# A change to a kernel

A Trainium2 kernel in raw Bass. Each change is traced through the code before it is run; then its result is given, and at the end why.

## The inputs

The reference program's inputs, by name, type and shape:

~~~text
L0_attn_x: float32 [1, 1024, 256]
L0_attn_Wq: float32 [16, 256, 16]
L0_attn_bq: float32 [16, 16]
L0_attn_Wk: float32 [16, 256, 16]
L0_attn_bk: float32 [16, 16]
L0_attn_Wv: float32 [16, 256, 16]
L0_attn_bv: float32 [16, 16]
L0_attn_Wo: float32 [256, 256]
L0_attn_bo: float32 [256]
L0_ffn_router_w: float32 [32, 256]
L0_ffn_router_b: float32 [32]
L0_ffn_gate_w: float32 [32, 192, 256]
L0_ffn_up_w: float32 [32, 192, 256]
L0_ffn_down_w: float32 [32, 256, 192]
L0_ffn_shared_gate_w: float32 [192, 256]
L0_ffn_shared_up_w: float32 [192, 256]
L0_ffn_shared_down_w: float32 [256, 192]
L1_attn_wq: float32 [256, 256]
L1_attn_wk: float32 [256, 256]
L1_attn_wv: float32 [256, 256]
L1_attn_wo: float32 [256, 256]
L1_ffn_w_norm: float32 [256]
L1_ffn_w_router: float32 [256, 32]
L1_ffn_w_gate: float32 [32, 256, 176]
L1_ffn_w_up: float32 [32, 256, 176]
L1_ffn_w_down: float32 [32, 176, 256]
L1_ffn_sw_gate: float32 [256, 704]
L1_ffn_sw_up: float32 [256, 704]
L1_ffn_sw_down: float32 [704, 256]
L1_ffn_w_shared_gate: float32 [256, 1]
~~~

## The kernel

This version passes the check below. Parts that the changes do not touch are left out, as marked.

~~~python
import numpy as np
import concourse.bass as bass
from concourse import mybir
from contextlib import ExitStack
F32 = mybir.dt.float32
BF16 = mybir.dt.bfloat16
I32 = mybir.dt.int32
U32 = mybir.dt.uint32
ALU = mybir.AluOpType
ACT = mybir.ActivationFunctionType
AX = mybir.AxisListType
P = 128
T = 1024
NT = T // P
D = 256
KD = D // P
H = 16
DH = D // H
HG = 4
NG = H // HG
CH = 512
NC = T // CH
TPC = CH // P
E = 32
K = 4
# ... lines 26 to 32 left out
Q_PARTS = (0, 0, 0, 1, 1, 1, 2)
K_PARTS = (0, 1, 2, 0, 1, 2, 0)
# ... lines 35 to 38 left out
KQ = NPROD * DH
NSH = 2
KX = KQ + NSH
GP = HG * DH
INTER = (192, 176)
SHARED = (192, 704)
HALF = P // 2
FULL = 1
SFULL = tuple(w // P for w in SHARED)
# ... lines 48 to 50 left out
TILES = (64, 32)
NROWT = K * T // P
NTILE = (NROWT + E - 1, E)
E0 = (0, NTILE[0])
NR = (E, E + 1)
RING = 4
ROW_RING = 8
OUT_RING = 4
LAG = RING - 1
# ... lines 60 to 63 left out
QT = NT // QUARTERS
ON_PE = ((2, 3, 6, 7), (6, 7))
def uses(g, ring):
    return g // ring + 1
# ... lines 68 to 75 left out
RANKS, LISTS = 0, 1
# ... lines 77 to 99 left out
RB = 3
# ... lines 101 to 114 left out
    later = [x for g, c in PHASES[NC:] for x in maxima(g, c)]
# ... lines 116 to 157 left out
DVE_PARTS = ((0, 0), (0, 1))
POOL_PARTS = ((1, 0), (1, 1))
# ... lines 160 to 174 left out
    def step(self, ins):
        self.n += 1
        ins.then_inc(self.sem, 1)
    def wait(self, back=0):
        self.eng.wait_ge(self.sem, self.n - back)
    def until(self, n):
        self.eng.wait_ge(self.sem, n)
    def link(self, ins):
        self.step(ins)
        self.wait()
def build(nc, a, out):
    ctx = ExitStack()
    with ctx:
        sems = {}
        def S(name):
            if name not in sems:
                sems[name] = ctx.enter_context(nc.semaphore(name))
            return sems[name]
# ... lines 193 to 205 left out
        def sb(name, shape, dt=F32):
            return ctx.enter_context(nc.sbuf_tensor(name, shape, dt))
# ... lines 208 to 212 left out
        hb = sb("hb", [P, NT, D])
# ... lines 214 to 216 left out
        before = sb("before", [P, P], BF16)
        ones = sb("ones", [P, P], BF16)
# ... lines 219 to 233 left out
        V = sb("V", [P, NT, H, 32])
        w_sgu = sb("w_sgu", [P, KD, 2 * SHARED[1]])
# ... lines 236 to 239 left out
        QA = sb("QA", [P, H, T], BF16)
        KA = sb("KA", [P, H, T], BF16)
        X = sb("X", [P, 10240])
# ... lines 243 to 275 left out
        def gate_diag(x, k):
            n = (K * x + k) * P
            return diags[0][:, n:n + P] if x < PARTS else diags[1][:, k * P:(k + 1) * P]
        eact = X[:, 2048:3072].rearrange("p (r n) -> p r n", r=RING)
        esilu = X[:, 3072:4096].rearrange("p (r n) -> p r n", r=RING)
# ... lines 281 to 288 stand in the diff
        w_ex = KAf[:, 0:ROW_RING * EW].rearrange("p (r n) -> p r n", r=ROW_RING)
        w_rest = X[:, 6144:6144 + ROW_RING // 2 * D].rearrange("p (r n) -> p r n", r=ROW_RING // 2)
# ... lines 291 to 295 left out
        lane = sb("lane", [P, 1])
        token = [sb(f"token{L}", [P, TILES[L]], I32) for L in range(2)]
        row_of_slot = [sb(f"row_of_slot{L}", [P, NROWT], I32) for L in range(2)]
        row_limit = sb("row_limit", [P, 1])
        spare_row = sb("spare_row", [P, TILES[0]])
        token_less = X[:, 7168:7168 + TILES[0]]
        filler = X[:, 7232:7232 + TILES[0]]
        token_rows_i = X[:, 7424:7424 + TILES[0]].bitcast(I32)
# ... lines 304 to 332 stand in the diff
        tix = sb("tix", [P, NT, 8], U32)
        picked = sb("picked", [P, NT, E], BF16)
        gate = sb("gate", [P, NT, K])
        gall = sb("gall", [P, NT, E])
        minus, minus_up = gall[:, :, 0:8], gall[:, :, 8:16]
        gsum = sb("gsum", [P, NT])
        sgate = sb("sgate", [P, NT])
        cnt = sb("cnt", [E, 1])
# ... lines 341 to 348 left out
        texp_i = X[0:1, 7552:7552 + TILES[0]].bitcast(I32)
        ps = ctx.enter_context(nc.psum_tensor("ps", [P, 8, CH], F32))
        block = ctx.enter_context(nc.Block())
        @block.sync
        def _(sp):
# ... lines 354 to 362 left out
            def row_of(dst, name, sem):
                n = dst.shape[1]
                sp.dma_start(dst[:, :], a[name].rearrange("(o n) -> o n", o=1).broadcast_to([P, n])).then_inc(sem, 16)
            def expert_constants(L):
# ... lines 367 to 369 left out
                sp.dma_start(w_sgu[:, :, 0:n], a[f"sgu{L}"]).then_inc(S("w_shared"), 16)
# ... lines 371 to 380 left out
            sp.dma_start(bias_qkv[:, :, :], a["bqkv"]).then_inc(S("bias_qkv"), 16)
            for L in range(2):
                if L == 1:
                    sp.wait_ge(S("unit0"), UNIT_NO["proj", 1, 1] + 1)
                    attention_weights(1)
                if L == 0:
                    sp.wait_ge(S("consts"), 1)
                for x in range(NSH):
                    sp.dma_start(KA[KQ + x:KQ + x + 1, :, :], ones[:, :]).then_inc(S("k_ones"), 16)
                for m in range(KD):
                    for e in range(2):
                        g = 2 * m + e
                        for j, part in COPY_ORDER[m]:
                            dst, those = ((QA, Q_PARTS), (KA, K_PARTS))[j]
# ... lines 395 to 448 left out
                if L == 0:
                    rows_out(1)
                    sp.wait_ge(S("segments"), 1)
                def weights_in(i):
                    g = E0[L] + i
                    e = expert_of(i)
                    if i >= ROW_RING:
                        sp.wait_ge(S("e_down"), g - ROW_RING + 1)
# ... lines 457 to 461 left out
                    elif i >= ROW_RING:
                        sp.wait_ge(S("e_down"), g - ROW_RING + 2)
# ... lines 464 to 470 left out
                            rows_out(n)
                    even = weights_in(i)
# ... lines 473 to 485 stand in the diff
                    for n in range(NC if k == K - 1 else 1):
                        w = NT // (NC if k == K - 1 else 1)
                        sp.dma_start(dst[:, n * w:(n + 1) * w, :],
# ... lines 489 to 496 left out
        def _(pool):
# ... lines 498 to 501 left out
            ch.step(pool.memset(row_limit[:, :], float(T)))
            ch.step(pool.memset(spare_row[:, :], float(2 * T)))
            for t in (identf, identb, mask_q):
# ... lines 505 to 512 stand in the diff
            ch.step(pool.iota(iota_t[:, :], pattern=[[1, TILES[0]]], base=0, channel_multiplier=0,
                              allow_small_or_imprecise_dtypes=True))
            ch.step(pool.iota(iota_p[:, :], pattern=[[1, P]], base=0, channel_multiplier=0,
                              allow_small_or_imprecise_dtypes=True))
            ch.wait()
# ... lines 518 to 521 left out
            for t in (identf, identb):
                ch.step(pool.affine_select(out=t[:, :], in_=t[:, :], compare_op=ALU.not_equal, fill=1.0,
                                           base=0, pattern=[[-1, P]], channel_multiplier=1))
            ch.step(pool.affine_select(out=mask_q[:, :], in_=mask_q[:, :], compare_op=ALU.is_ge, fill=-BIG,
# ... lines 526 to 536 stand in the diff
            for L in range(2):
                if L == 1:
                    pool.wait_ge(S("e_down"), NTILE[0])
# ... lines 540 to 555 left out
                for st, (_, _, c, b) in enumerate(STEPS):
# ... lines 557 to 566 left out
                    pool.affine_select(out=block_p, in_=block_p, compare_op=ALU.is_ge, fill=0.0, base=0,
                                       pattern=[[0, HG], [1, P]], channel_multiplier=-1).then_inc(S(f"masked{L}"), 1)
                pool.wait_ge(S(f"unit{L}"), UNIT_NO["proj", 1, 1] + 1)
                f = SFULL[L]
                if L == 0:
                    pool.memset(ones_f, 1.0).then_inc(S("zero_rest"), 1)
                    pool.wait_ge(S("zero_rest"), 1)
                pool.memset(acts[L][HALF:P, f * T:(f + 1) * T], 0.0).then_inc(S("zero_rest"), 1)
                pool.memset(w_sdn[HALF:P, f, :], 0.0).then_inc(S("zero_rest"), 1)
                for x in range(2):
                    no = HALF * (1 - x)
                    pool.memset(eact[no:no + HALF, x::2, P:2 * P], 0.0).then_inc(S("zero_rest"), 1)
                def rows_in(i):
# ... lines 580 to 582 left out
                    pool.indirect_dma_start(
                        out=rows[:, g % ROW_RING, :], out_offset=None, in_=token_rows[L],
                        in_offset=bass.IndirectOffsetOnAxis(ap=row_of_slot[L][:, i:i + 1], axis=0),
# ... lines 586 to 591 stand in the diff
                        in_=erows[:, g % OUT_RING, :], in_offset=None,
                        bounds_check=K * T + SPARE * TILES[0] - 1, oob_is_err=False)\
# ... lines 594 to 626 stand in the diff
            pe.wait_ge(S("consts"), 1)
            def turn_out(tag, n):
                return S("xT_act" if n == 0 else "xT_dve"), turned(tag) + KD
            def transposes(src, ready):
                for n in range(NC):
                    pe.wait_ge(*ready[n])
                    for k in range(KD):
                        for i in range(TPC):
                            mm = pe.transpose(ps[:, KD * n + k, i * P:(i + 1) * P],
                                              src[:, TPC * n + i, k * P:(k + 1) * P], identf[:, :])
                        mm.then_inc(S("turned"), 1)
            for L in range(2):
# ... lines 639 to 819 left out
                if L == 0:
                    for j in range(NT):
                        mm = pe.matmul(ps[0:E, LISTS, 0:1], picked[:, j, :], ones[:, 0:1], start=(j == 0), stop=(j == NT - 1))
                    mm.then_inc(S("counts"), 1)
                for i in range(NT):
                    for j in range(i + 1):
                        mm = pe.matmul(ps[:, RANKS, i * E:(i + 1) * E], (ones if j < i else before)[:, :],
                                       picked[:, j, :], start=(j == 0), stop=(j == i))
                mm.then_inc(S(f"ranks{L}"), 1)
                if L == 0:
# ... lines 830 to 841 stand in the diff
                def list_tokens():
                    wide = 2 * NROWT
                    parts = token_parts
                    for q in range(QUARTERS):
# ... lines 846 to 848 left out
                        for i in range(QT * q, QT * (q + 1)):
                            for k in range(K):
                                mm = pe.matmul(ps[:, LISTS, 2 * P:2 * P + wide], at_place[:, i, k, :],
                                               parts[:, i, k, :, :].rearrange("p a n -> p (a n)"),
                                               start=(i == 0 and k == 0), stop=(i == NT - 1 and k == K - 1))
                    mm.then_inc(S("token_ps"), 1)
                actv = acts[L][:, 0:nsc * T].rearrange("p (c t) -> p c t", c=nsc)
                def shared_down(i):
# ... lines 857 to 859 left out
                    for j in range(nsc):
                        mm = pe.matmul(ps[:, shared_bank(L, i), 0:D], actv[:, j, i * P:(i + 1) * P], w_sdn[:, j, :],
                                       start=(j == 0), stop=(j == nsc - 1))
                    mm.then_inc(S("sh_down"), 1)
# ... lines 864 to 870 stand in the diff
                    for i in range(NT):
                        shared_down(i)
# ... lines 873 to 882 left out
                def e_transpose(i):
                    g = NROWT * L + i
                    r = g % ROW_RING
                    pe.wait_ge(S(f"rows_{r}"), 16 * uses(g, ROW_RING))
                    if g >= 2:
                        pe.wait_ge(S("rowsT"), g - 1)
                    for k in range(KD):
                        mm = pe.transpose(ps[:, g % 2, k * P:(k + 1) * P], rows[:, r, k * P:(k + 1) * P], identf[:, :])
                    mm.then_inc(S("e_tr"), 1)
# ... lines 892 to 905 stand in the diff
                    for m in range(UPC):
                        for k in range(KD):
                            col = (k * UPC + m) * P
                            mm = pe.matmul(ps[:, 2 + g % RING, m * P:(m + 1) * P], w_ex[:, r, col:col + P],
                                           rowsT_all[:, k, bass.ds(at, P)] if L == 0 else rowsT(L, i)[:, k, :],
                                           start=(k == 0), stop=(k == KD - 1))
                    mm.then_inc(S("e_up"), 1)
                def e_down(i):
                    g = E0[L] + i
                    r = g % ROW_RING
# ... lines 916 to 923 stand in the diff
                                   start=False, stop=True)
                    mm.then_inc(S("e_down"), 1)
                pe.wait_ge(S("dest_done"), L + 1)
                pe.wait_ge(S(f"s_act{L}"), nsc * NC)
                if L == 0:
                    pe.wait_ge(S("segments"), 1)
                places_of = {}
# ... lines 931 to 935 left out
                for i in range(NTILE[L] + LAG):
                    if i < NTILE[L]:
                        load_place(i + 1)
                        while turned_to <= min(turn_before(i), NROWT - 1):
                            e_transpose(turned_to)
                            turned_to += 1
# ... lines 942 to 949 stand in the diff
                        e_down(i - LAG)
                for i in range(TPC if L == 1 else NT, NT):
                    shared_down(i)
                if L == 0:
                    for x, i in enumerate(ON_PE[0]):
                        pe.matmul(ps[:, 2 + x, 0:D], identf[:, :], shout[:, i, :], start=True, stop=False)
                for k in range(K):
                    pe.wait_ge(S("gate_diag"), K * len(ON_PE[0]) * L + len(ON_PE[L]) * (k + 1))
# ... lines 958 to 964 stand in the diff
        @block.scalar
        def _(act):
            for L in range(2):
                def xT_copy():
                    for k in range(KD):
                        act.wait_ge(S("turned"), NC * turned(f"a{L}") + k + 1)
                        nc.scalar.activation(xT[:, k, 0:CH], ps[:, k, :], ACT.Copy).then_inc(S("xT_act"), 1)
                def turn_copy(x):
                    n = UNIT_NO[x]
                    act.wait_ge(S(f"unit{L}"), n + 1)
                    if L == 0 and x[0] == "yT":
                        ins = nc.scalar.activation(xT[:, 0, CH:T], ps[:, n % RB, :], ACT.Identity, bias=bias_qkv[:, 2, 0:1])
                    else:
                        ins = nc.scalar.activation(xT[:, 0, CH:T], ps[:, n % RB, :], ACT.Copy)
                    ins.then_inc(S(f"turn_act{L}"), 1)
# ... lines 980 to 982 left out
                if L == 1:
                    act.wait_ge(S("summed0"), 1)
                    act.wait_ge(S("planes_ps"), len(ON_PE[0]))
                    nc.scalar.activation(V[:, :, :, DH + 1:].rearrange("p t h d -> p (t h) d"),
                                         empty[:, 0:1].rearrange("p (a b) -> p a b", a=1)
                                         .broadcast_to([P, NT * H, 32 - DH - 1]), ACT.Copy).then_inc(S("v_pad"), 1)
# ... lines 989 to 1094 left out
                def shared_silu(u):
# ... lines 1096 to 1101 left out
                    else:
                        ins = nc.scalar.activation(ssilu[HALF:HALF + srest, q % 2, :], ps[0:srest, up_bank(L, u, 0), :],
                                                   ACT.Silu)
                    ins.then_inc(S("s_silu"), 1)
                def token_hi():
# ... lines 1107 to 1110 left out
                    for i in range(NT):
                        for k in range(K):
                            ins = nc.scalar.activation(parts[:, i, k, 0, :], (in_tile if L == 0 else onehot)[:, i, k, :],
                                                       ACT.Copy, scale=float(i * P + (k - K) * T))
                        ins.then_inc(S("token_hi"), 1)
# ... lines 1116 to 1119 left out
                if L == 0:
                    norm(TPC, xn[:, TPC, 0:D], xres[:, TPC, :])
                    norm(TPC + 1, xn[:, TPC + 1, 0:D], xres[:, TPC + 1, :])
# ... lines 1123 to 1129 stand in the diff
                    for i in range(TPC, NT):
                        norm(i, hb[:, i, :], xres[:, i, :])
# ... lines 1132 to 1136 left out
                    nc.scalar.activation(sgate[:, :], lg[:, :, E], ACT.Tanh, scale=0.5).then_inc(S("sgate"), 1)
# ... lines 1138 to 1184 left out
        def _(dve):
# ... lines 1186 to 1231 left out
            for L in range(2):
# ... lines 1233 to 1324 left out
                def add_output(c):
                    t0, t1 = TPC * c, TPC * (c + 1)
                    scales(t0, t1)
                    def stats_in(i):
                        ins = v.bn_stats(stats[:, i, :], xres[:, i, :])
                        if i % 2 == 1:
                            ins.then_inc(S(f"unit_out{L}"), 1)
# ... lines 1332 to 1343 left out
                def pick(c):
                    t0, t1 = TPC * c, TPC * (c + 1)
                    tiles = range(t0, t1)
                    dve.wait_ge(*out_of(("logits", c, 0)))
                    for i in tiles:
                        ch.step(v.max(top[:, i, :], lg[:, i, 0:E]))
                    ch.wait()
                    for i in tiles:
# ... lines 1352 to 1364 stand in the diff
                                        ALU.add).then_inc(S(f"picked{L}"), 1)
                def out_of(x):
# ... lines 1367 to 1434 left out
                    shared_mult(3)
                    shared_mult(5)
# ... lines 1437 to 1447 stand in the diff
                         .then_inc(S("less_top1"), 1)
                def gates():
                    dve.wait_ge(S(f"gate_exp{L}"), 1 + L)
                    ch.link(v.tensor_reduce(gsum[:, :], gate[:, :, :] if L == 0 else gall[:, :, :], AX.X, ALU.add))
                    ch.link(v.reciprocal(gsum[:, :], gsum[:, :]))
                    if L == 0:
                        ch.link(v.tensor_scalar(gsum[:, :], gsum[:, :], 1.8, None, ALU.mult))
                    v.tensor_tensor(xn[:, :, GATES_AT:W], gate[:, :, :],
                                    gsum[:, :].rearrange("p (t o) -> p t o", o=1).broadcast_to([P, NT, K]), ALU.mult)\
                     .then_inc(S("gates"), 1)
                    dve.wait_ge(S("gates"), L + 1)
# ... lines 1459 to 1465 stand in the diff
                    ch.step(v.tensor_scalar(sgate[:, :], sgate[:, :], 1.0, 0.5, ALU.add, ALU.mult))
                dve.wait_ge(S(f"ranks{L}"), 1)
# ... lines 1468 to 1478 stand in the diff
                    ch.step(v.tensor_scalar(dest[:, :, :], rank, CAP - 0.5, SKIP, ALU.is_gt, ALU.mult))
                    ch.link(v.tensor_scalar(tbeg[:, :], iota_e[:, :], -float(CAP), None, ALU.mult))
                    ch.link(v.tensor_tensor(dest[:, :, :], dest[:, :, :], rank, ALU.add))
                    ins = v.tensor_tensor(dest[:, :, :], dest[:, :, :],
                                          tbeg[:, :].rearrange("p (o e) -> p o e", o=1).broadcast_to([P, NT, E]), ALU.add)
                ins.then_inc(S("dest_done"), 1)
# ... lines 1485 to 1490 left out
                def token_lo(q):
                    those = slice(QT * q, QT * (q + 1))
                    v.tensor_scalar(parts[:, those, :, 1, :], (in_tile if L == 0 else onehot)[:, those, :, :],
                                    lane[:, 0:1], None, ALU.mult).then_inc(S("token_lo"), 1)
                def at_places(q):
                    for i in range(QT * q, QT * (q + 1)):
                        for k in range(K):
                            ins = v.tensor_scalar(at_place[:, i, k, :], iota_p[:, :], place[:, i, k:k + 1], None, ALU.is_equal)
                    ins.then_inc(S("at_place"), 1)
                def tokens():
                    n = NROWT
                    less, fill, token_row = token_less[:, 0:n], filler[:, 0:n], token_rows_i[:, 0:n]
                    dve.wait_ge(S("token_ps"), L + 1)
                    ch.link(v.tensor_copy(fill, ps[:, LISTS, 2 * P + n:2 * P + 2 * n]))
                    v.tensor_tensor(less, ps[:, LISTS, 2 * P:2 * P + n], fill, ALU.add).then_inc(S("less"), 1)
                    dve.wait_ge(S("less"), L + 1)
                    if L == 0:
                        ch.link(v.tensor_scalar(token_row, less, float(K * T), None, ALU.add))
                        v.tensor_scalar(row_of_slot[0][:, :], token_row, T - 1, None, ALU.bitwise_and).then_inc(S("tokens"), 1)
                    else:
# ... lines 1511 to 1550 stand in the diff
                    ch.link(v.tensor_scalar(tile_i, slot_i, 7, None, ALU.arith_shift_right))
                    ch.step(v.tensor_copy(place, place_i))
                    ch.link(v.tensor_copy(tile_no, tile_i))
                    v.tensor_tensor(in_tile, iota_t[:, 0:NROWT].rearrange("p (a b n) -> p a b n", a=1, b=1)
                                    .broadcast_to([P, NT, K, NROWT]),
                                    tile_no.rearrange("p t (k o) -> p t k o", o=1).broadcast_to([P, NT, K, NROWT]),
                                    ALU.is_equal).then_inc(S("in_tile"), 1)
# ... lines 1558 to 1567 left out
                else:
# ... lines 1569 to 1579 left out
                    def gated(tiles):
                        for i in tiles:
                            dve.wait_ge(S("sh_down"), NT + i + 1)
                            v.scalar_tensor_tensor(shout[:, i, :], ps[:, shared_bank(L, i), 0:D], sgate[:, i:i + 1], hb[:, i, :],
                                                   ALU.mult, ALU.add).then_inc(S("sh_sb"), 1)
                    gated(range(TPC))
                def e_mult(i):
# ... lines 1587 to 1589 left out
                    if g >= RING:
                        dve.wait_ge(S("e_down"), g - RING + 1)
# ... lines 1592 to 1594 left out
                    at = HALF * (g % 2)
                    v.tensor_tensor(eact[at:at + erest, r, P:2 * P], ps[up, 2 + r, 2 * P:3 * P],
                                    esilu[up, r, P:2 * P], ALU.mult).then_inc(S("e_act"), 1)
                def e_out(i):
                    g = E0[L] + i
# ... lines 1600 to 1621 stand in the diff
                            ins.then_inc(S("summed0"), 1)
                        else:
                            ch.step(ins)
# ... lines 1625 to 1654 left out
                scales(0, NT)
                if L == 0:
                    add_scaled(range(NT), summed,
                               lambda i: ch.step(v.bn_stats(stats[:, i, :], xres[:, i, :])))
                    owe(False, 0, NT)
                    scales(0, NT)
                else:
                    ch.link(shift_of(0, NT))
                    v.tensor_tensor(shift[:, :], shift[:, :], owed[:, :], ALU.add).then_inc(S("scaled"), 1)
                    for i in range(NT):
                        dve.wait_ge(S("normed"), NORMED["sum1"] + i + 1)
                        v.tensor_tensor(xres[:, i, :], xres[:, i, :], shout[:, i, :], ALU.add).then_inc(S("final"), 1)
# ... lines 1667 to 1689 left out
        fill = [(0, 0)] * (gate.ndim - 1) + [(0, HALF - (gate.shape[-1] - n))]
# ... lines 1691 to 1720 left out
~~~

## The check

Each version is built for the chip and then run in the instruction-level simulator with its race detector on. The run must end, and the outputs must be finite and agree with the reference within bounds. A version can fail by a data race, a semaphore race, a deadlock, NaN or inf, wrong values, a read of memory that it has not written, or a refusal by the build. The simulator fills memory that was never written with NaN and refuses most reads of bytes that still belong to an earlier tile. The race detector takes semaphore waits and drains, with what follows from them, as order. Queue order serves between TensorE's matmuls and transposes, except in the row-tile case below; on another engine it does not order a compute instruction's write after an earlier compute instruction's read, whatever the distance. It also counts as data races, when nothing orders them, two engines on one PSUM bank and 32-partition quadrant, reads included; two matmuls from different row tiles of one tiling mode into one bank and quadrant; and two Pool instructions in which different Q7 cores both read or both write the same 16 partitions, the cores being counted from each operand's start partition. A wait on an engine's compute instruction covers its earlier compute instructions. Most reads of SBUF or PSUM bytes last written under another tensor's name are refused, padding included.

## Change 1, to the kernel above

~~~diff
--- before.py
+++ after.py
@@ -281,8 +281,8 @@
         ssilu = X[:, 3072:4096].rearrange("p (r n) -> p r n", r=2)
         shout = X[:, 4096:6144].rearrange("p (t n) -> p t n", t=NT)
         Vall = V[:, :, :, :].rearrange("p a b c -> p (a b c)")
-        sums = [t.rearrange("p (t n) -> p t n", t=NT) for t in
-                (Vall[:, 2048:4096], X[:, 8192:10240], Vall[:, 0:2048], X[:, 6144:8192])]
+        sums = [[t.rearrange("p (t n) -> p t n", t=NT) for t in (Vall[:, 2048:4096], X[:, 8192:10240], Vall[:, 0:2048], last)]
+                for last in (hb[:, :, :].rearrange("p t n -> p (t n)"), X[:, 6144:8192])]
         onehot = X[:, 8192:9216].rearrange("p (t k e) -> p t k e", t=NT, k=K)
         prod = X[:, 9216:10240].rearrange("p (t k e) -> p t k e", t=NT, k=K)
         Vf = V[:, :, :, :].rearrange("p a b c -> p (a b c)")
@@ -304,29 +304,28 @@
         iota_e = sb("iota_e", [P, E])
         iota_t = sb("iota_t", [P, TILES[0]])
         iota_p = sb("iota_p", [P, P], BF16)
-        seg = X[:, 1024:1280].rearrange("p (a n) -> p a n", a=4)
-        seg_of = X[0:E, 1280:1536].rearrange("p (a n) -> p a n", a=4)
+        seg = X[:, 1024:1216].rearrange("p (a n) -> p a n", a=3)
+        seg_of = X[0:E, 1280:1472].rearrange("p (a n) -> p a n", a=3)
         ones_f = X[:, 1536:1664]
-        less_T = X[0:NROWT, 1664:1792]
-        row_tile = X[:, 1792:1856]
-        row_tile_is = X[0:NROWT, 1856:1920]
+        list_parts = X[0:NROWT, 1664:1792].bitcast(BF16).rearrange("p (a n) -> p a n", a=2)
+        row_at = X[:, 1792:1856]
         in_seg = X[:, 1920:1984]
         upto_c = X[0:E, 1984:1984 + E]
         seg_row = X[:, 7616:7680]
         seg_at = X[0:1, 7680:7744].bitcast(I32)
-        in_plane = X[0:1, 7824:8016].rearrange("o (k m x) -> o k m x", k=K - 1, x=OUT_RING)
-        plane_f = X[0:1, 8016:8028].rearrange("o (k x) -> o k x", x=OUT_RING)
-        plane_rows = X[0:1, 8028:8040].bitcast(I32)
-        span = X[0:E, 7744:7746]
-        span_i = X[0:E, 7746:7748].bitcast(I32)
-        span_t = X[0:E, 7748:7750]
+        used = X[0:1, 7824:7888]
+        used_f = X[0:1, 7888:7888 + OUT_RING]
+        used_rows = X[0:1, 7892:7892 + OUT_RING].bitcast(I32)
+        list_i = X[0:NROWT, 7904:8032].bitcast(I32)
+        list_halves = X[0:NROWT, 8032:8160].bitcast(I32)
+        row_list = w_sgu[:, :, :].rearrange("p k n -> p (k n)")[0:2, 0:K * T // 2].bitcast(BF16)
+        seg_i = X[0:E, 7746:7747].bitcast(I32)
+        row_from = X[0:E, 7748:7749]
         seg_n = X[0:E, 7750:7751]
         row_end = X[0:E, 7751:7752]
-        seg_range = X[0:E, 7752:7754]
-        tile_less = X[0:E, 7754:7755]
+        seg_range = X[0:E, 7752:7755]
         is_seg = X[0:E, 7756:7820]
-        upto = sb("upto", [E, E], BF16)
-        since = sb("since", [E, 2, E], BF16)
+        upto = sb("upto", [E, 2, E], BF16)
         upto_n = sb("upto_n", [E, 2 * E], BF16)
         lg = sb("lg", [P, NT, E + 1])
         top = sb("top", [P, NT, 8])
@@ -473,13 +472,12 @@
                 if L == 0:
                     sp.wait_ge(S("segments"), 2)
                     sp.wait_ge(S("e_tr"), NROWT)
-                for k, dst in enumerate(sums):
-                    if L == 0 and k < K - 1:
-                        those = [sp.value_load(plane_rows[0:1, at:at + 1], min_val=16, max_val=16 * uses(NTILE[0] - 1, OUT_RING))
-                                 for at in range(k * OUT_RING, (k + 1) * OUT_RING)]
-                        for x in range(OUT_RING):
-                            sp.wait_ge(S(f"written_{x}"), those[x])
-                    else:
+                    those = [sp.value_load(used_rows[0:1, x:x + 1], min_val=16, max_val=16 * uses(NTILE[0] - 1, OUT_RING))
+                             for x in range(OUT_RING)]
+                    for x in range(OUT_RING):
+                        sp.wait_ge(S(f"written_{x}"), those[x])
+                for k, dst in enumerate(sums[L]):
+                    if L == 1:
                         for x in range(OUT_RING):
                             g = E0[L] + NTILE[L] - K + k - x
                             sp.wait_ge(S(f"written_{g % OUT_RING}"), 16 * uses(g, OUT_RING))
@@ -505,8 +503,7 @@
                 ch.step(pool.memset(t[:, :], 0.0))
             for t in (before, ones):
                 ch.step(pool.memset(t[:, :], 1.0))
-            ch.step(pool.memset(upto[:, :], 1.0))
-            ch.step(pool.memset(since[:, :, :], 1.0))
+            ch.step(pool.memset(upto[:, :, :], 1.0))
             ch.step(pool.memset(minus, -float(E)))
             ch.step(pool.iota(iota_e[:, :], pattern=[[-1, E]], base=0, channel_multiplier=0,
                               allow_small_or_imprecise_dtypes=True))
@@ -526,11 +523,9 @@
                                        base=0, pattern=[[-1, P]], channel_multiplier=1))
             ch.step(pool.affine_select(out=before[:, :], in_=before[:, :], compare_op=ALU.is_ge, fill=0.0,
                                        base=-1, pattern=[[1, P]], channel_multiplier=-1))
-            ch.step(pool.affine_select(out=upto[:, :], in_=upto[:, :], compare_op=ALU.is_ge, fill=0.0,
-                                       base=-1, pattern=[[1, E]], channel_multiplier=-1))
             for x in range(2):
-                ch.step(pool.affine_select(out=since[:, x, :], in_=since[:, x, :], compare_op=ALU.is_ge, fill=0.0,
-                                           base=-x, pattern=[[-1, E]], channel_multiplier=1))
+                ch.step(pool.affine_select(out=upto[:, x, :], in_=upto[:, x, :], compare_op=ALU.is_ge, fill=0.0,
+                                           base=x - 1, pattern=[[1, E]], channel_multiplier=-1))
             ch.wait()
             pool.memset(empty[:, 0:1], 0.0).then_inc(S("consts"), 1)
             pool.wait_ge(S("consts"), 1)
@@ -586,6 +581,8 @@
                         bounds_check=T - 1, oob_is_err=False).then_inc(S(f"rows_{g % ROW_RING}"), 16)
                 def rows_to_outs(i):
                     g = E0[L] + i
+                    if L == 0:
+                        pool.wait_ge(S("e_token"), g + 1)
                     pool.wait_ge(S("e_sb"), g + 1)
                     pool.indirect_dma_start(
                         out=outs[L], out_offset=bass.IndirectOffsetOnAxis(ap=token[L][:, i:i + 1], axis=0),
@@ -594,33 +591,35 @@
                         .then_inc(S(f"written_{g % OUT_RING}"), 16)
                 if L == 0:
                     pool.wait_ge(S("span"), 1)
-                    ch.link(pool.tensor_copy(span_t, span_i))
-                    ch.link(pool.tensor_tensor(seg_n, span_t[:, 1:2], span_t[:, 0:1], ALU.subtract))
-                    ch.link(pool.tensor_scalar(seg_n, seg_n, 0.0, 1.0, ALU.max, ALU.add))
-                    pool.tensor_scalar(upto_n[:, :], since[:, :, :].rearrange("p a e -> p (a e)"), seg_n, None, ALU.mult)\
+                    ch.link(pool.tensor_copy(seg_n, seg_i))
+                    pool.tensor_scalar(upto_n[:, :], upto[:, :, :].rearrange("p a e -> p (a e)"), seg_n, None, ALU.mult)\
                         .then_inc(S("upto"), 1)
-                    ch.step(pool.tensor_tensor(row_end, span[:, 0:1], cnt[:, :], ALU.add))
                     pool.wait_ge(S("seg_range"), 1)
-                    ch.link(pool.tensor_scalar(seg_range, seg_range, -1.0, float(NTILE[0]), ALU.mult, ALU.add))
-                    ch.step(pool.tensor_tensor(tile_less, span_t[:, 0:1], seg_range[:, 0:1], ALU.subtract))
-                    ch.step(pool.tensor_scalar(is_seg, iota_t[0:E, :], seg_range[:, 0:1], None, ALU.is_ge))
-                    ch.link(pool.tensor_scalar(seg_of[:, 0, :], iota_t[0:E, :], seg_range[:, 1:2], None, ALU.is_lt))
+                    ch.step(pool.tensor_scalar(row_from, seg_range[:, 1:2], float(-P), seg_range[:, 0:1], ALU.mult, ALU.add))
+                    ch.step(pool.tensor_tensor(row_end, seg_range[:, 0:1], cnt[:, :], ALU.add))
+                    ch.step(pool.tensor_scalar(is_seg, iota_t[0:E, :], seg_range[:, 1:2], None, ALU.is_ge))
+                    ch.link(pool.tensor_scalar(seg_of[:, 0, :], iota_t[0:E, :], seg_range[:, 2:3], None, ALU.is_lt))
                     ch.link(pool.tensor_tensor(is_seg, is_seg, seg_of[:, 0, :], ALU.mult))
-                    for x, one in enumerate((span[:, 0:1], row_end, tile_less)):
+                    for x, one in enumerate((row_from, row_end)):
                         ch.step(pool.tensor_scalar(seg_of[:, x, :], is_seg, one, None, ALU.mult))
                     ch.wait()
-                    pool.tensor_scalar(seg_of[:, 3, :], is_seg, lane[0:E, 0:1], None, ALU.mult).then_inc(S("seg_of"), 1)
+                    pool.tensor_scalar(seg_of[:, 2, :], is_seg, lane[0:E, 0:1], None, ALU.mult).then_inc(S("seg_of"), 1)
                 pool.wait_ge(S("tokens"), L + 1)
                 pool.wait_ge(S("rows_out"), 16 * NC * (L + 1))
                 for i in range(ROWS_EARLY):
                     rows_in(i)
+                if L == 0:
+                    pool.wait_ge(S("lists_in"), 1)
+                    for x in range(2):
+                        pool.dma_start(row_list[x:x + 1, :].rearrange("o (t n) -> o t n", t=NROWT), list_parts[:, x, :])\
+                            .then_inc(S("row_list"), 16)
                 if L == 1:
                     pool.wait_ge(S("outs_zero"), 16 * K)
                 for i in range(NTILE[L]):
                     if i + ROWS_EARLY < NROWT:
                         rows_in(i + ROWS_EARLY)
-                    if i == 0:
-                        pool.wait_ge(S("places"), L + 1)
+                    if L == 1 and i == 0:
+                        pool.wait_ge(S("places"), 1)
                     rows_to_outs(i)
         @block.tensor
         def _(pe):
@@ -830,12 +829,12 @@
                     pe.wait_ge(S("upto"), 1)
                     pe.wait_ge(S("zero_rest"), 1)
                     pe.matmul(ps[:, LISTS, E:2 * E], ones_f[0:E, :], upto_c, start=True, stop=True)
-                    pe.matmul(ps[0:E, LISTS, 2 * E:2 * E + 1], upto_c, ones_f[0:E, 0:1], start=True, stop=True)\
+                    pe.matmul(ps[0:E, 6, 0:1], upto_c, ones_f[0:E, 0:1], start=True, stop=True)\
                       .then_inc(S("begins"), 1)
                     shared_up(2, (1,))
                     pe.wait_ge(S("upto"), 2)
                     for x in range(2):
-                        mm = pe.matmul(ps[0:E, LISTS, 2 * E + 1 + x:2 * E + 2 + x], upto_n[:, E * x:E * (x + 1)], ones[0:E, 0:1],
+                        mm = pe.matmul(ps[0:E, 6, 1 + x:2 + x], upto_n[:, E * x:E * (x + 1)], ones[0:E, 0:1],
                                        start=True, stop=True)
                     mm.then_inc(S("begins"), 1)
                     shared_up(3)
@@ -864,7 +863,7 @@
                 if L == 0:
                     pe.wait_ge(S("seg_of"), 1)
                     pe.wait_ge(S("dest_done"), 1)
-                    pe.matmul(ps[:, RANKS, 0:4 * TILES[0]], ones_f[0:E, :], seg_of.rearrange("p a n -> p (a n)"),
+                    pe.matmul(ps[:, RANKS, 0:3 * TILES[0]], ones_f[0:E, :], seg_of.rearrange("p a n -> p (a n)"),
                               start=True, stop=True).then_inc(S("seg_ps"), 1)
                     list_tokens()
                     pe.wait_ge(S("zero_rest"), 1 + 4)
@@ -892,14 +891,16 @@
                 def turn_list():
                     pe.wait_ge(S("less"), 1)
                     pe.transpose(ps[0:NROWT, 7, 0:P], token_less[:, 0:NROWT], identf[:, :]).then_inc(S("lists_ps"), 1)
-                def spread_list():
-                    pe.wait_ge(S("lists_in"), 2)
-                    pe.matmul(ps[:, 7, P:P + TILES[0]], less_T, row_tile_is, start=True, stop=True).then_inc(S("lists_ps"), 1)
+                def row_ids(i):
+                    if i == 0:
+                        pe.wait_ge(S("row_list"), 32)
+                    pe.matmul(ps[:, 6 + i % 2, D:D + 1], row_list[0:2, bass.ds(places_of.pop(i), P)], ones[0:2, 0:1],
+                              start=True, stop=True)
                 def e_up(i):
                     g = E0[L] + i
                     r = g % ROW_RING
                     pe.wait_ge(S("rowsT"), NROWT * L + rows_before(i))
-                    at = places_of.pop(i) if L == 0 else None
+                    at = places_of[i] if L == 0 else None
                     pe.wait_ge(S(f"w_{r}"), 32 * uses(g, ROW_RING))
                     if g >= RING:
                         pe.wait_ge(S("e_act"), 2 * (g - RING + 1))
@@ -916,8 +917,8 @@
                     pe.wait_ge(S("e_act"), 2 * g + 2)
                     if g >= 2:
                         pe.wait_ge(S("e_sb"), g - 1)
-                    if g == 1:
-                        pe.wait_ge(S("places"), 1)
+                    if L == 0:
+                        row_ids(i)
                     pe.matmul(ps[:, 6 + g % 2, 0:D], eact[:, g % RING, 0:P], w_ex[:, r, KD * UPC * P:EW],
                               start=True, stop=False)
                     mm = pe.matmul(ps[:, 6 + g % 2, 0:D], eact[:, g % RING, P:2 * P], w_rest[:, r // 2, :],
@@ -942,8 +943,8 @@
                         if L == 0 and i == 2:
                             pe.wait_ge(S("sh_sb"), NT)
                         e_up(i)
-                    if L == 0 and i < 2:
-                        (turn_list, spread_list)[i]()
+                    if L == 0 and i == 0:
+                        turn_list()
                     if L == 1 and i == LAG:
                         pe.wait_ge(S("sh_sb"), NT + TPC)
                     if i >= LAG:
@@ -958,7 +959,7 @@
                     for x, i in enumerate(ON_PE[L]):
                         if x == 0 or k == K - 1:
                             pe.wait_ge(S(f"sum_in_{k}_{i // TPC if k == K - 1 else 0}"), 16 * (L + 1))
-                        mm = pe.matmul(ps[:, 2 + x, 0:D], gate_diag(x, k), sums[k][:, i, :],
+                        mm = pe.matmul(ps[:, 2 + x, 0:D], gate_diag(x, k), sums[L][k][:, i, :],
                                        start=(k == 0 and L == 1), stop=(k == K - 1))
                         if k == K - 1:
                             mm.then_inc(S("planes_ps"), 1)
@@ -1123,7 +1124,7 @@
                     turn_copy(("fT", 1, 0))
                     shared_silu(2)
                     act.wait_ge(S("begins"), 2)
-                    nc.scalar.activation(seg_range, ps[0:E, LISTS, 2 * E + 1:2 * E + 3], ACT.Copy).then_inc(S("seg_range"), 1)
+                    nc.scalar.activation(seg_range, ps[0:E, 6, 0:3], ACT.Copy).then_inc(S("seg_range"), 1)
                     shared_silu(3)
                     token_hi()
                 else:
@@ -1352,13 +1353,14 @@
                         ch.step(v.max_index(tix[:, i, :], top[:, i, :], lg[:, i, 0:E]))
                     ch.wait()
                     ch.link(v.tensor_scalar(minus[:, t0:t1, 0:K], tix[:, t0:t1, 0:K], -1.0, None, ALU.mult))
-                    for i in tiles:
-                        ch.step(v.max(minus_up[:, i, :], minus[:, i, :]))
-                    ch.wait()
+                    if L == 1:
+                        for i in tiles:
+                            ch.step(v.max(minus_up[:, i, :], minus[:, i, :]))
+                        ch.wait()
                     ch.link(v.tensor_tensor(
                         onehot[:, t0:t1],
                         iota_e[:, :].rearrange("p (a b e) -> p a b e", a=1, b=1).broadcast_to([P, TPC, K, E]),
-                        minus_up[:, t0:t1, 0:K].rearrange("p t (k o) -> p t k o", o=1).broadcast_to([P, TPC, K, E]),
+                        (minus, minus_up)[L][:, t0:t1, 0:K].rearrange("p t (k o) -> p t k o", o=1).broadcast_to([P, TPC, K, E]),
                         ALU.is_equal))
                     with nc.allow_low_precision(reason="zeros and ones"):
                         v.tensor_reduce(picked[:, t0:t1, :], onehot[:, t0:t1].rearrange("p t k e -> p t e k"), AX.X,
@@ -1437,11 +1439,12 @@
                 take_unit(("logits", 1, 0))
                 pick(1)
                 def top_less():
-                    ch.link(v.tensor_tensor(prod[:, :, :, :], onehot[:, :, :, :],
-                                            lg[:, :, 0:E].rearrange("p t (o e) -> p t o e", o=1)
-                                            .broadcast_to([P, NT, K, E]), ALU.mult))
-                    ch.link(v.tensor_reduce(gate[:, :, :], prod[:, :, :, :], AX.X, ALU.add))
-                    ins = v.tensor_tensor(gate[:, :, :], gate[:, :, :], top[:, :, 0:1].broadcast_to([P, NT, K]), ALU.subtract)
+                    if L == 1:
+                        ch.link(v.tensor_tensor(prod[:, :, :, :], onehot[:, :, :, :],
+                                                lg[:, :, 0:E].rearrange("p t (o e) -> p t o e", o=1)
+                                                .broadcast_to([P, NT, K, E]), ALU.mult))
+                        ch.link(v.tensor_reduce(gate[:, :, :], prod[:, :, :, :], AX.X, ALU.add))
+                    ins = v.tensor_tensor(gate[:, :, :], top[:, :, 0:K] if L == 0 else gate[:, :, :], top[:, :, 0:1].broadcast_to([P, NT, K]), ALU.subtract)
                     ins.then_inc(S(f"less_top{L}"), 1)
                     if L == 1:
                         v.tensor_tensor(gall[:, :, :], lg[:, :, 0:E], top[:, :, 0:1].broadcast_to([P, NT, E]), ALU.subtract)\
@@ -1459,7 +1462,9 @@
                 if L == 0:
                     dve.wait_ge(S("counts"), 1)
                     ch.link(v.tensor_copy(cnt[:, :], ps[0:E, LISTS, 0:1]))
-                    v.tensor_scalar(upto_c, upto[:, :], cnt[:, 0:1], None, ALU.mult).then_inc(S("upto"), 1)
+                    v.tensor_scalar(upto_c, upto[:, 0, :], cnt[:, 0:1], None, ALU.mult).then_inc(S("upto"), 1)
+                    ch.link(v.tensor_scalar(seg_i, cnt[:, :], float(P - 1), None, ALU.add))
+                    v.tensor_scalar(seg_i, seg_i, 7, None, ALU.arith_shift_right).then_inc(S("span"), 1)
                 else:
                     shared_mult(4)
                     dve.wait_ge(S("sgate"), 1)
@@ -1468,11 +1473,7 @@
                 rank = ps[:, RANKS, 0:NT * E].rearrange("p (t e) -> p t e", t=NT)
                 if L == 0:
                     dve.wait_ge(S("begins"), 1)
-                    ch.step(v.tensor_copy(span[:, 0:1], ps[0:E, LISTS, 2 * E:2 * E + 1]))
                     ch.link(v.tensor_copy(tbeg[:, :], ps[:, LISTS, E:2 * E]))
-                    ch.link(v.scalar_tensor_tensor(span[:, 1:2], span[:, 0:1], -1.0, cnt[:, :], ALU.add, ALU.add))
-                    ch.link(v.tensor_copy(span_i, span))
-                    v.tensor_scalar(span_i, span_i, 7, None, ALU.arith_shift_right).then_inc(S("span"), 1)
                     ins = v.tensor_tensor(dest[:, :, :], rank,
                                           tbeg[:, :].rearrange("p (o e) -> p o e", o=1).broadcast_to([P, NT, E]), ALU.add)
                 else:
@@ -1511,40 +1512,35 @@
                         ch.link(v.scalar_tensor_tensor(fill, less, 0.0, spare_row[:, 0:n], ALU.is_equal, ALU.mult))
                         v.scalar_tensor_tensor(token[L][:, 0:n], less, float(K * T), fill, ALU.add, ALU.add)\
                          .then_inc(S("places"), 1)
-                        dve.wait_ge(S("places"), 2)
+                        dve.wait_ge(S("places"), 1)
                         ch.step(v.tensor_scalar(token_row, token[L][:, 0:n], T - 1, None, ALU.bitwise_and))
                         ch.link(v.tensor_scalar(fill, less, 0.0, row_limit[:, 0:1], ALU.is_equal, ALU.mult))
                         v.tensor_tensor(row_of_slot[L][:, :], token_row, fill, ALU.add).then_inc(S("tokens"), 1)
                 def segments():
                     dve.wait_ge(S("seg_ps"), 1)
-                    ch.link(v.tensor_copy(seg.rearrange("p a n -> p (a n)"), ps[:, RANKS, 0:4 * TILES[0]]))
-                    ch.step(v.tensor_copy(texp_i[:, :], seg[0:1, 3, :]))
-                    ch.link(v.tensor_tensor(row_tile, seg[:, 2, :], iota_t[:, :], ALU.add))
-                    v.tensor_scalar(seg_at, row_tile[0:1, :], float(P), float((NROWT - 1) * P), ALU.mult, ALU.min)\
-                     .then_inc(S("segments"), 1)
-                def plane_counts():
-                    ch.step(v.memset(seg[0:1, 3, NTILE[0]:], float(E)))
-                    ch.wait()
-                    for k in range(K - 1):
-                        ch.step(v.tensor_scalar(in_plane[:, k, :, :].rearrange("o m x -> o (m x)"), seg[0:1, 3, :],
-                                                float(E - K + k) + 0.5, 16.0, ALU.is_le, ALU.mult))
-                    ch.wait()
-                    ch.link(v.tensor_reduce(plane_f, in_plane.rearrange("o k m x -> o k x m"), AX.X, ALU.add))
-                    v.tensor_copy(plane_rows, plane_f.rearrange("o k x -> o (k x)")).then_inc(S("segments"), 1)
+                    ch.link(v.tensor_copy(seg.rearrange("p a n -> p (a n)"), ps[:, RANKS, 0:3 * TILES[0]]))
+                    ch.step(v.tensor_copy(texp_i[:, :], seg[0:1, 2, :]))
+                    ch.link(v.scalar_tensor_tensor(row_at, iota_t[:, :], float(P), seg[:, 0, :], ALU.mult, ALU.add))
+                    v.tensor_scalar(seg_at, row_at[0:1, :], float((NROWT - 1) * P), None, ALU.min).then_inc(S("segments"), 1)
+                def used_segments():
+                    ch.link(v.tensor_scalar(used, seg[0:1, 1, :], 0.0, 16.0, ALU.is_gt, ALU.mult))
+                    ch.link(v.tensor_reduce(used_f, used.rearrange("o (m x) -> o x m", x=OUT_RING), AX.X, ALU.add))
+                    v.tensor_copy(used_rows, used_f).then_inc(S("segments"), 1)
                 def places():
-                    v.tensor_scalar(row_tile_is, row_tile[0:NROWT, :], lane[0:NROWT, 0:1], None, ALU.is_equal)\
-                     .then_inc(S("lists_in"), 1)
-                    ch.link(v.tensor_scalar(seg_row, row_tile, float(P), lane[:, 0:1], ALU.mult, ALU.add))
-                    ch.step(v.tensor_tensor(in_seg, seg_row, seg[:, 0, :], ALU.is_ge))
+                    ch.link(v.tensor_scalar(seg_row, row_at, float((NROWT - 1) * P), lane[:, 0:1], ALU.min, ALU.add))
+                    ch.step(v.tensor_tensor(in_seg, seg_row, row_at, ALU.is_ge))
                     ch.link(v.tensor_tensor(seg_row, seg_row, seg[:, 1, :], ALU.is_lt))
                     ch.link(v.tensor_tensor(in_seg, in_seg, seg_row, ALU.mult))
                     ch.link(v.scalar_tensor_tensor(filler, in_seg, 0.0, spare_row[:, :], ALU.is_equal, ALU.mult))
+                    ch.link(v.tensor_scalar(filler, filler, float(K * T), None, ALU.add))
                     dve.wait_ge(S("lists_ps"), 1)
-                    v.tensor_copy(less_T, ps[0:NROWT, 7, 0:P]).then_inc(S("lists_in"), 1)
-                    dve.wait_ge(S("lists_ps"), 2)
-                    ch.link(v.tensor_tensor(seg_row, ps[:, 7, P:P + TILES[0]], in_seg, ALU.mult))
-                    v.scalar_tensor_tensor(token[0][:, :], seg_row, float(K * T), filler, ALU.add, ALU.add)\
-                     .then_inc(S("places"), 1)
+                    ch.link(v.tensor_scalar(list_i, ps[0:NROWT, 7, 0:P], float(K * T), None, ALU.add))
+                    for x, bits in enumerate((K * T - HALF, HALF - 1)):
+                        ch.link(v.tensor_scalar(list_halves, list_i, bits, None, ALU.bitwise_and))
+                        ins = v.tensor_copy(list_parts[:, x, :], list_halves)
+                        if x == 0:
+                            ch.link(ins)
+                    ins.then_inc(S("lists_in"), 1)
                 if L == 0:
                     ch.link(v.tensor_copy(slot_i, slot[:, :, :]))
                     ch.step(v.tensor_scalar(place_i, slot_i, P - 1, None, ALU.bitwise_and))
@@ -1600,22 +1596,26 @@
                     dve.wait_ge(S("e_down"), g + 1)
                     if g >= OUT_RING:
                         dve.wait_ge(S(f"written_{g % OUT_RING}"), 16 * uses(g - OUT_RING, OUT_RING))
+                    if L == 0:
+                        v.scalar_tensor_tensor(token[0][:, i:i + 1], ps[:, 6 + i % 2, D:D + 1], in_seg[:, i:i + 1],
+                                               filler[:, i:i + 1], ALU.mult, ALU.add).then_inc(S("e_token"), 1)
                     v.tensor_copy(erows[:, g % OUT_RING, :], ps[:, 6 + g % 2, 0:D]).then_inc(S("e_sb"), 1)
                 for i in range(NTILE[L] + LAG):
                     if L == 0 and i == ROW_RING:
-                        plane_counts()
+                        used_segments()
                     if i < NTILE[L]:
                         e_mult(i)
+                    if i == NTILE[L] + LAG - 2:
+                        gates()
                     if i >= LAG:
                         e_out(i - LAG)
-                gates()
                 added = {}
                 def add_plane(k, tiles):
                     dve.wait_ge(S(f"sum_in_{k}_{tiles[0] // TPC if k == K - 1 else 0}"), 16 * (L + 1))
                     for i in tiles:
                         if i in added:
                             ch.until(added[i])
-                        ins = v.scalar_tensor_tensor(shout[:, i, :], sums[k][:, i, :],
+                        ins = v.scalar_tensor_tensor(shout[:, i, :], sums[L][k][:, i, :],
                                                      xn[:, i, GATES_AT + k:GATES_AT + k + 1], shout[:, i, :],
                                                      ALU.mult, ALU.add)
                         if L == 0 and (k, i) == (K - 2, on_dve[-1]):
~~~

### Trace

1. Hunks in order.
- `sums` becomes two lists. For L=0, plane 3 is now `hb`; for L=1 it is X[6144:8192].
- Constants: `seg` and `seg_of` have three planes. `list_parts`, `list_i`, `list_halves` and `used*` are new views in X, and `row_list` is a view in `w_sgu`. `upto` is [E,2,E] and replaces `since`.
- SP: at L=0 it waits on `written_x` with four loaded counts from `used_rows` before any plane.
- Pool: `upto` masks are built with base x-1. Segment arithmetic uses `seg_i` and `seg_range` of three columns. Two DMAs into `row_list` increment `row_list`, `rows_to_outs` waits on `e_token`, and `places` now counts only L=1.
- PE: the one-column begin matmuls move to bank 6, `RANKS` gets 192 columns, and `row_ids` writes column D of bank 6 or 7.
- ACT: copies bank 6 columns 0:3 to `seg_range`.
- DVE: L=0 skips the second sort and the gather of logits. `segments`, `used_segments` and `places` are rewritten, `e_out` writes `token[0]` one column at a time, and `gates()` moves earlier.

2. Views. `list_parts` takes 128 fp32 words, or 256 bf16, so [32,2,128]. `row_list` takes 2048 words, or 4096 bf16, and `w_sgu` has 2*1408 = 2816 words. `used` is 7824:7888, `used_f` 7888:7892, `used_rows` 7892:7896, `list_i` 7904:8032 and `list_halves` 8032:8160. These end before `onehot` at 8192. They are disjoint.

3. Segment arithmetic. `seg_i` = (cnt+127)>>7, the number of tiles of an expert. `upto[:,0,:]` is strict and `upto[:,1,:]` inclusive, so the matmuls give first and end segment, while `upto_c` gives the first row. `row_from` = begin - 128*first. `row_at` = 128*i + row_from. With cnt 200 and 70: expert 0 has segments 0 and 1, with row_at 0 and 128. Expert 1 has first=2 and row_from=200-256=-56, so row_at=200. The starts are right. `row_end` is 200 and 270.

4. Does the bank 6 group survive? Column 0 is written first, then two later `start=True` matmuls write columns 1 and 2. By the Trainium skill's PSUM page a start clears bits over the bank and leaves data, so column 0 stays. Whether `shared_up(2, (1,))` uses bank 6 in between is in left-out lines.

5. SP counts. Used segments are contiguous from 0. With n=40 used, each residue x gets 10, hence 160. `written_x` reaches 16*uses for all 63 tiles, so these waits can be met. `segments` is incremented by `segments()` and by `used_segments()` at i=8, matching the wait for 2.

6. Could Pool, PE and DVE wait in a ring? `turn_list` at i=0 gives `lists_ps` 1. `places()` needs that, then gives `lists_in` 1. Pool issues two DMAs, 32 in all, and PE waits 32 in `row_ids(0)` at i=3. None of `e_up` 0..2 needs a scatter. `e_token` is incremented once in each `e_out`, after `e_down`. No cycle shows, though the place of the `places()` call is left out.

7. `places_of`: `e_up(i)` reads the entry and `row_ids(i)` pops it three trips later, so each is popped once. The largest start is 31*128 = 3968 and 3968+128 = 4096, within `row_list`.

8. PE banks. `row_ids(i)` writes 6+i%2 column 256 after the `e_sb` wait for g-1 covers `e_out(i-2)`, whose token read precedes its `e_sb` copy. The following matmul writes columns 0:256 and clears only bits. DVE reads column 256 after `e_down` g+1. Ordered.

9. What value does column D carry? `token_hi` scales by `float(i * P + (k - K) * T)`, and `token_lo` adds the lane. For tile 0, choice 0 and lane 5, the list entry is -4096+5 = -4091. The last entry, k=3, i=7, lane 127, is -1. So `less` runs from -4096 to -1. `list_i` adds `float(K * T)`: 5 and 4095. The masks are 4032 and 63: 5 gives 0 and 5, 4095 gives 4032 and 63. Both halves have at most six significant bits and are exact in bf16. `row_ids` sums the two with ones, so the result is 5 and 4095, already the destination row.

10. What does `e_out` add to it? It computes ps*`in_seg` + `filler`. `filler` starts as (in_seg == 0)*`spare_row`, which is 0 inside a segment. Then `ch.link(v.tensor_scalar(filler, filler, float(K * T), None, ALU.add))` makes it 4096 inside too. So lane 5 gets 5*1+4096 = 4101, and the last gets 4095+4096 = 8191. The old line multiplied the negative `less` and added K*T once: -4091+4096 = 5. The offset is now added twice, in `list_i` and in `filler`.

11. Does a later line take 4096 off? Pool uses `token[L][:, i:i + 1]` directly as the offset into `outs[L]`, with bound `K * T + SPARE * TILES[0] - 1`. Nothing subtracts. Middle trip i=30 uses the same `filler` formula, and so does i=62. Every valid index is at least 4096, so planes 0..3 at rows 0..4095 of `outs[0]` receive nothing. Indices past the bound are dropped without error because `oob_is_err=False`, so the semaphores still count.

12. Are those DRAM rows filled by someone else? The only printed wait on `outs_zero` is under `if L == 1`, with no counterpart before the L=0 scatters. In the passing version the 4096 slots are full, so L=0 needs no zeroing. SP then loads all four planes into `sums[0]`, and PE and DVE multiply them by the gates. Unwritten memory is NaN in the simulator.

13. Remaining places. `hb` as the L=0 plane 3: its L=0 readers and L=1 writers are largely left out. `w_sgu` reload for L=1: `row_list` reads end with the last `row_ids`, and the reload's wait is left out. `top[:, :, 0:K]` minus top 0 matches the unsorted `minus` order used for `onehot`. `gates()` writes `xn` and needs `gate_exp0`, raised after `less_top0`; neither depends on expert tiles in what is printed.

14. Weighing. The doubled K*T holds on every schedule: the L=0 expert rows never reach rows 0..4095. The possible races on `w_sgu`, `hb` or bank 6 rest on unseen lines and are ranked below it. The forecast is NaN from the unwritten rows of `outs[0]`. A report as an unwritten read, or finite wrong values if those rows were pre-filled in left-out code, is the next likeliest.

Verdict before the run: it produces NaN or inf (chance of passing: 5 in 100).

### Result

The version failed with a data race.

~~~text
RaceCondition: Single-core race (core 0)
WRITE(outs0) without proper synchronization with prior op WRITE(outs0) that updates written_2 to 16, but this WRITE only waited on written_2 >= 0. Both are SDMA packets (numbered per (queue, engine) ring, over the whole run, in the order their producers registered them): prior is packet #20 on SWDGE queue 0 (qPoolDynamic) engine 1; current is packet #22 on SWDGE queue 0 (qPoolDynamic) engine 2: different SDMA engines of one queue, and nothing but a waited semaphore orders packets across engines. Remedy: wait the earlier DMA's semaphore before issuing the later one, or keep every packet of one  [cut]
Prior Instruction I-1921 :  PL DMACopy out=[dt.float32@outs0_set:[[256, 5120], [1, 256]]] in=[dt.float32@X_set+512:[[10240, 128], [1, 256]], dt.int32@token0_set+2:[[64, 128], [1, 1]], R[Pool_val_5119_1919]] queue=qPoolDynamic mode=Copy oob_is_err=False cce_op=AluOpType.bypass single_packet=False ant_dge_precooked=False  update:S[written_2]+=16
Current Instruction I-1930 :  PL DMACopy out=[dt.float32@outs0_set:[[256, 5120], [1, 256]]] in=[dt.float32@X_set+768:[[10240, 128], [1, 256]], dt.int32@token0_set+3:[[64, 128], [1, 1]], R[Pool_val_5119_1928]] queue=qPoolDynamic mode=Copy oob_is_err=False cce_op=AluOpType.bypass single_packet=False ant_dge_precooked=False  update:S[written_3]+=16
~~~

## Trying a fix

Step 10 found this. I-1921 scatters through token0+2, I-1930 through token0+3; with `K * T` added twice, valid indices enter the spare rows of outs0's 5120, where columns can collide. The message is cut. `filler` must carry `K * T` only outside segments.

~~~diff
--- before.py
+++ after.py
@@ -1532,6 +1532,6 @@
                     ch.link(v.tensor_tensor(seg_row, seg_row, seg[:, 1, :], ALU.is_lt))
                     ch.link(v.tensor_tensor(in_seg, in_seg, seg_row, ALU.mult))
-                    ch.link(v.scalar_tensor_tensor(filler, in_seg, 0.0, spare_row[:, :], ALU.is_equal, ALU.mult))
-                    ch.link(v.tensor_scalar(filler, filler, float(K * T), None, ALU.add))
+                    ch.link(v.tensor_scalar(filler, spare_row[:, :], float(K * T), None, ALU.add))
+                    ch.link(v.scalar_tensor_tensor(filler, in_seg, 0.0, filler, ALU.is_equal, ALU.mult))
                     dve.wait_ge(S("lists_ps"), 1)
                     ch.link(v.tensor_scalar(list_i, ps[0:NROWT, 7, 0:P], float(K * T), None, ALU.add))
~~~

Inside a segment `filler` becomes 0, so `token[0]` is the list entry, 0 to 4095 and unique; outside it is `spare_row` plus 4096, as before the change. Instruction count and space stay the same, and each in-place step is linked. The risk is a fault behind this one: the reload of `w_sgu` for L=1 against `row_list`, or `hb` as plane 3, both guarded by left-out lines. That risk is moderate. Chance of passing: 77 in 100.

The patched version failed with a data race.

~~~text
RaceCondition: Single-core race (core 0)
WRITE(KA) without proper synchronization with prior op READ(KA) which is PE instruction #1581, but this WRITE is only synchronized with PE instructions through #1580. The current op is SDMA packets on HWDGE queue of SP (qSPDynamicHW) engines 0,1,2,3,4,5,6,7,8,9,10,11,12,13,14,15 (#222 on engine 0).
Prior Instruction I-6414 :  PE Matmult out=[dt.float32@ps_set+2560:[[4096, 128], [1, 128]]] in=[dt.float32@QA_set:R[PE_tmp_6412][[8192, 128], [1, 128]], dt.float32@KA_set+3072:[[8192, 128], [1, 128]]] start_tensor_calc=True stop_tensor_calc=False tile_size=(128, 128) tile_position=(0, 0) 
[cut]
~~~

### A second try, on top of the first

The first fault is gone: the outs0 race no longer shows, and another that it hid does. I-6414 writes ps_set+2560, bank 5, and reads KA_set+3072. With a slot of 1024 words, as that offset suggests, this is ring slot 3, the first `e_up` matmul of a tile such as 59. PE issues it right after `e_down(i - LAG)`, hence #1581 against #1580. The message is cut; the SP write is likely a layer 1 load such as `k_ones`. The kernel's plane 3 waited for scatters 59 to 62, so `e_sb`, `e_down` and every `e_up` preceded it. The change's `if L == 1:` dropped that, and SP's used counts omit trailing tiles. Plane 3 must wait again; a wait only before `k_ones` would leave other users of `sum_in_3` uncovered.

~~~diff
--- before.py
+++ after.py
@@ -478,5 +478,5 @@
                         sp.wait_ge(S(f"written_{x}"), those[x])
                 for k, dst in enumerate(sums[L]):
-                    if L == 1:
+                    if L == 1 or k == K - 1:
                         for x in range(OUT_RING):
                             g = E0[L] + NTILE[L] - K + k - x
~~~

At L=0 and k=3 the waits name tiles 62 down to 59, one for each ring semaphore, so all 63 scatters and the PE reads before them precede the layer 1 writes of SP. Planes 0 to 2 still go after the used segments, and `hb` stays the fourth buffer. All 63 scatters are issued without these loads, so no deadlock shows. The risk left is reuse of `hb` or `w_sgu` in layer 1, behind left-out lines. Chance of passing: 76 in 100.

The patched version passed the check.

The pass confirms both edits together; neither was tested alone to a pass, and the patched version was not run on a chip. It cures both faults, giving up plane 3's load right after the used segments. One reading was wrong: for tile 59, `e_down(i - LAG)` is `e_down(56)`, issued after `e_up(59)`; `e_down(55)` of trip 58 comes before it. The need for cover beyond the `k_ones` write rests on left-out lines.

## Why change 1 failed

With the doubled 4096, first choices (destinations 0 to 1023) land in rows 4096 to 5119, in bounds, where padding lanes may also go. Valid destinations stay distinct, so the overlap is likely a shifted first choice in one tile against a padding lane in the other; the lines that finish `spare_row` are left out. By the Trainium skill's DMA page, nothing orders DMAs across engines except a waited completion semaphore. Before the change no such wait was needed: valid rows stayed below 4096. A chip would be harmed: no expert row reaches the four planes that SP loads (not run).

The second fault breaks the rule that a DMA's write must follow a wait that covers, directly or by what follows from it, another engine's last read of its bytes. The used counts cover the used segments alone, yet PE also runs `e_up` for the unused ones and reads `w_ex` in `KA`. The static wait before plane 3 had covered those reads.

The trace in hindsight. Steps 9 and 10 found the faulty line and the right sums. Step 11 said that valid indices are at least 4096 and that "Indices past the bound are dropped", but never asked what lies between 4096 and the bound `K * T + SPARE * TILES[0] - 1`. `rows_to_outs` waits on `e_token` and `e_sb`; the latter follows the scatter four tiles back, through `e_out`, not the neighbouring one. A race there comes before SP reads any plane, so the NaN of step 12 could only follow it (not run). Step 14 ranked races below NaN and listed only `w_sgu`, `hb` and bank 6.

Step 5 tested only that the loaded counts can be met. It never asked what the removed static wait on the last L=0 tiles had ordered for later writes, and the second run failed on exactly that, in `KA`. The worries of step 13 about `hb` and `w_sgu` did not show in the patched version, which passed.

To carry over. When scatter indices are rebuilt from separate valid and padding terms, evaluate both for a few rows and check that their ranges stay disjoint within the bound. When a wait on all tiles becomes a wait on the used ones, list every later write that the old wait had ordered after the unused tiles' reads.
